# A change to a kernel

A Trainium2 kernel in raw Bass. Each change is traced through the code before it is run; then its result is given, and at the end why.

## The inputs

From the reference program:

~~~python
kernel_name = 'mk_conv_preact_d2_conv_nchw384_r2_38612b'
~~~

The reference program's inputs, by name, type and shape:

~~~text
x: float32 [4, 192, 32, 32]
L0_conv_ln_w: float32 [48]
L0_conv_ln_b: float32 [48]
L0_conv_w_qkv: float32 [80, 48]
L0_conv_bn1_g: float32 [80]
L0_conv_bn1_b: float32 [80]
L0_conv_bn1_m: float32 [80]
L0_conv_bn1_v: float32 [80]
L0_conv_w_proj: float32 [192, 192]
L0_conv_bn2_g: float32 [192]
L0_conv_bn2_b: float32 [192]
L0_conv_bn2_m: float32 [192]
L0_conv_bn2_v: float32 [192]
L1_conv_temperature: float32 [8, 1, 1]
L1_conv_qkv_w: float32 [576, 192]
L1_conv_proj_w: float32 [192, 192]
L1_conv_proj_b: float32 [192]
L1_conv_dw1_w: float32 [192, 192, 1, 1]
L1_conv_dw1_b: float32 [192]
L1_conv_dw2_w: float32 [192, 1, 3, 3]
L1_conv_dw2_b: float32 [192]
L1_conv_cp_in_w: float32 [32, 192, 1, 1]
L1_conv_cp_in_b: float32 [32]
L1_conv_ci1_w: float32 [32, 32, 1, 1]
L1_conv_ci1_b: float32 [32]
L1_conv_ci2a_w: float32 [32, 1, 3, 3]
L1_conv_ci2a_b: float32 [32]
L1_conv_ci2b_w: float32 [32, 1, 7, 7]
L1_conv_ci2b_b: float32 [32]
L1_conv_ci2c_w: float32 [32, 32, 1, 1]
L1_conv_ci2c_b: float32 [32]
L1_conv_cp_out_w: float32 [192, 32, 1, 1]
L1_conv_cp_out_b: float32 [192]
L1_conv_sp_in_w: float32 [96, 192, 1, 1]
L1_conv_sp_in_b: float32 [96]
L1_conv_sp_dw_w: float32 [96, 1, 3, 3]
L1_conv_sp_dw_b: float32 [96]
L1_conv_sp_out_w: float32 [192, 48, 1, 1]
L1_conv_sp_out_b: float32 [192]
~~~

## The kernel

This version passes the check below. Parts that the changes do not touch are left out, as marked.

~~~python
from contextlib import ExitStack
import numpy as np
import concourse.bass as bass
from concourse import mybir
F32 = mybir.dt.float32
F32R = mybir.dt.float32r
ALU = mybir.AluOpType
ACT = mybir.ActivationFunctionType
AX_X = mybir.AxisListType.X
B, C, HH, WW = 4, 192, 32, 32
N = HH * WW
P = 128
CH = C // 2
GROUP = C // 32
PD, QK = 48, 16
QKV = 2 * QK + PD
NKT = N // P
HB = N // 2
QB = N // 4
C6 = C // 6
# ... lines 21 to 25 left out
SP2 = 64
SPN = SP2 + PD
CB = C - P
# ... lines 29 to 59 left out
SLOT1, TURN1 = (0, 1, 1, 1), (0, 0, 1, 2)
SLOTF, TURNF = (0, 0, 0, 0), (0, 1, 2, 3)
SLOT2, TURN2 = (0, 0, 0, 1), (0, 1, 2, 0)
# ... lines 63 to 67 left out
    def of(self, b):
        return self.sems[self.slot[b]]
class Tiles:
    pass
def build(nc, x, params, out):
    with ExitStack() as ctx:
        def sb(name, shape, dt=F32, on=ctx):
            return on.enter_context(nc.sbuf_tensor(name, shape, dt))
# ... lines 76 to 82 left out
        def chain1(name, *counts):
            return chain(name, SLOT1, TURN1, counts)
        def chainf(name, *counts):
            return chain(name, SLOTF, TURNF, counts)
        def chain2(name, *counts):
            return chain(name, SLOT2, TURN2, counts)
# ... lines 89 to 94 left out
        def par(name):
            parts, off, cols = AT[name]
            return wt[0:parts, off:off + cols]
# ... lines 98 to 102 left out
        ident, ones = par("ident"), par("ones")
# ... lines 104 to 118 left out
        v1w = sb("v1w", [SPN + 1, 2, PD + 1])
        gav = sb("gav", [P, 2, 2, P])
# ... lines 121 to 135 left out
        wq = sb("wq", [P, 2, 2 * C])
        wspi = sb("wspi", [P, 2, SPN])
        wspoB = sb("wspoB", [SPN, 2, CB])
        wpr = sb("wpr", [P, 2, C])
        wp2 = sb("wp2", [P, C])
        wp2B = sb("wp2B", [P, 2 * P])
        wc1 = sb("wc1", [P, C])
        wc1B = sb("wc1B", [P, 2 * P])
        wph = sb("wph", [P, C])
        wphB = sb("wphB", [P, 2 * P])
# ... lines 146 to 180 left out
        def front_tiles():
            t = Tiles()
            t.xT = sb("xT", [P, NKT, C])
            t.prd = t.xT[:].rearrange("p t c -> p (t c)")[:, 0:4 * C].rearrange("p (v c) -> p v c", v=2)
            t.gram = sb("gram", [P, 2, C])
            t.tu = sb("tu", [P, 2, 2 * C])
# ... lines 187 to 193 stand in the diff
            t.ssum = sb("ssum", [CH, 2])
            t.srec = sb("srec", [CH, 2])
# ... lines 196 to 227 left out
        one, back = [], []
        with ExitStack() as early:
            one.append(block1_tiles(0, early))
        front = front_tiles()
# ... lines 232 to 237 left out
        front.cpA = sb("cpA", [P, PW, PW])
        front.cpB = sb("cpB", [P, BH, PW])
        pair = [pair_tiles(i) for i in range(2)]
# ... lines 241 to 243 left out
        one[0].scoreT_ps, one[1].scoreT_ps = psR, psA
        one[0].cen_ps, one[1].cen_ps = psR[:, 0:HB], psA[:, 0:HB]
        one[0].row_ps, one[1].row_ps = psR[:, HB:N], psO
        one[0].max_ps, one[1].max_ps = psR, psA
        one[0].den_ps, one[1].den_ps = psR[:, 0:HB], psA[:, 0:HB]
        one[0].y_ps, one[1].y_ps = psR, psA
        one[0].yB_ps, one[1].yB_ps = psS, psO
        one[0].gm_ps, one[1].gm_ps = (psS, psS), (psO, psO)
        one[0].o_ps, one[1].o_ps = psS, psO
        back[0].R = [psR[:, 0:HB], psR[:, HB:N], psS[:]]
        back[1].R = [psA[:, 0:HB], psA[:, HB:N], psO[:]]
        TAIL = (2, 0, 1)
# ... lines 256 to 259 left out
        s_zf = sem("front_borders_zeroed")
# ... lines 261 to 267 left out
        s_su, s_su2 = sem("setup_vector_steps"), sem("setup2_vector_steps")
# ... lines 269 to 275 stand in the diff
        gst1, gmm1 = chain1("block1_out_stats", 6, 4)
        xa_s, sq_s, rb_s, qk_s, qm_s, ex_s, oc_s = chain1("block1_scalar_steps", 2, 1, 1, 2, 2, NKT, 1)
        xm_s, = chain1("relu_normed", 2)
# ... lines 279 to 285 stand in the diff
        (tpa_s, t4_s, ue_s, gt_s, ae_s) = chain2("back_scalar_steps", 2, 1, 4, 2, 3)
        rn_s, = chainf("inverse_norms", 1)
        tpd_s, = chain2("t_shifted_copies", 32)
        ud_s, = chain2("ci2a_shifted_copies", 48)
        X_s, = chainf("normed2", 2)
        c1_s, = chainf("conv1_products", 2)
        spi_s, spo_s = chain2("spatial_products", 2, 2)
# ... lines 293 to 303 left out
        def rows(n):
            return slice(n * CB, (n + 1) * CB)
        def packed(g):
            return slice(g * SP2, g * SP2 + 2 + 3 * QK)
# ... lines 308 to 314 stand in the diff
            def twice(src):
                return src.unsqueeze(0).broadcast_to([2] + list(src.shape))
# ... lines 317 to 321 left out
            def load_x(b):
                xb = x[b].rearrange("h c n -> (h c) n")
                sp.dma_start(wide(xs[b]), xb[0:P, :]).then_inc(x_in[b][0], 16)
                for n in range(2):
                    sp.dma_start(xs[b][rows(n), 2, :], xb[P:C, n * HB:(n + 1) * HB]).then_inc(x_in[b][1], 16)
# ... lines 327 to 330 left out
            def load_biases():
# ... lines 332 to 335 left out
                sp.dma_start(bcp[:],
                             bias.unsqueeze(0).broadcast_to([4, C6, 1])).then_inc(s_w3, 16)
# ... lines 338 to 351 left out
            def store(c):
# ... lines 353 to 357 left out
                for n in range(2):
                    sp.dma_start(ob[P:C, n * HB:(n + 1) * HB], xs[c][rows(n), 2, :]).then_inc(s_out[c], 16)
# ... lines 360 to 380 left out
                sp.wait_ge(s_out[b], 16 * 4)
# ... lines 382 to 387 stand in the diff
                mm(psA[0:QKV, 0:PD + 1], par("wqkvT"), lnmat[:], start=True, stop=True).then_inc(s_pe, 1)
# ... lines 389 to 400 left out
            def setup2():
# ... lines 402 to 404 left out
                wv, wd = par2("wv"), par2("wdw1T")
# ... lines 406 to 411 left out
                mm(psA[:, N - 8:N - 7], par("ci2cT_rep"), par("b_ci2b"), start=True, stop=True).then_inc(s_pe, 1)
            def setup2_proj():
                pe.wait_ge(s_su2, 6)
# ... lines 415 to 423 left out
            def group_means(i, b):
                s, ps = stats[i][b], one[SLOT1[b]].gm_ps[i]
# ... lines 426 to 429 left out
                    pe.wait_ge(*gmm[1](b - 1, 1))
# ... lines 431 to 451 stand in the diff
                    for n in range(2):
                        last = mm(ps[rows(n), t * P:(t + 1) * P],
                                  s.rT[:, 2 * t + n:2 * t + n + 1].broadcast_to([P, SP2]), ident,
                                  start=True, stop=True)
                return last
            def rstd_rows(b):
                s = one[SLOT1[b]]
                pe.wait_ge(*rT_s(b, 1))
                spread(s, s.row_ps).then_inc(rbp_s.of(b), 1)
            def q_product(b):
                s = one[SLOT1[b]]
                pe.wait_ge(*xn_s(b, 1))
                if b == 1:
                    pe.wait_ge(*nm_s(0, NKT))
# ... lines 466 to 469 left out
            def k_product(b):
                s = one[SLOT1[b]]
                pe.wait_ge(*xn_s(b, 1))
                if b == 1:
                    pe.wait_ge(s_su2, 7)
# ... lines 475 to 478 left out
            def v_product(b):
# ... lines 480 to 482 left out
                if b >= 2:
# ... lines 484 to 491 stand in the diff
                if j == 0:
# ... lines 493 to 509 left out
            def max_rows(b):
                s = one[SLOT1[b]]
                pe.wait_ge(*nm_s(b, NKT + 3))
# ... lines 513 to 515 left out
            def scores_t(b, t):
# ... lines 517 to 521 left out
                ps = s.scoreT_ps
# ... lines 523 to 526 left out
            def pv(b, t):
# ... lines 528 to 531 left out
                for n in range(2):
                    last = mm(s.o_ps[rows(n), :], s.vt[:, t, :], s.pT[t % 2][:, n * HB:(n + 1) * HB],
                              start=(t == 0), stop=(t == NKT - 1))
                last.then_inc(pvd_s.of(b), 1)
            def denominators(b):
# ... lines 537 to 564 stand in the diff
                    pe.wait_ge(s_su2, 8)
                    pe.wait_ge(*nm_s(1, NKT))
                else:
                    pe.wait_ge(*mce_s(c - 1, 3))
# ... lines 569 to 584 stand in the diff
                    last = nc.tensor.transpose(front.F[(1, 0, 1)[k]][:, j * P:(j + 1) * P], pair[c % 2].X[:, k, j * P:(j + 1) * P], ident)
                last.then_inc(xtp_s.of(c), 1)
# ... lines 587 to 593 stand in the diff
                              start=(k < 2), stop=(k >= NKT - 2))
                last.then_inc(gp_s.of(c), 1)
# ... lines 596 to 602 stand in the diff
                last.then_inc(tup_s.of(c), 1)
            def head_scores(c):
# ... lines 605 to 624 stand in the diff
                for h in range(2):
                    last = nc.tensor.transpose(front.F[1][0:CH, h * CH:(h + 1) * CH], front.se[:, h, :], ident[0:CH, 0:CH])
                last.then_inc(at_s.of(c), 1)
            def attn_weights(c):
# ... lines 629 to 638 stand in the diff
                                  start=True, stop=True)
                last.then_inc(mp_s.of(c), 1)
            def t_weights(c):
# ... lines 642 to 648 stand in the diff
                                  start=(h == 0), stop=(h == 1))
                last.then_inc(mp_s.of(c), 1)
            def t_product(c):
                t = back[SLOT2[c]]
                pe.wait_ge(s_zb[SLOT2[c]], n_zb)
                if TURN2[c]:
                    pe.wait_ge(*oo_s(c - 1, 3))
                pe.wait_ge(*mte_s(c, 4))
# ... lines 657 to 660 left out
                for q in range(4):
                    last = mm(t.R[0][q * C6:(q + 1) * C6, 0:QB], pair[c % 2].wmc[:, 1 + q // 2, :],
                              pair[c % 2].X[:, 2, (q % 2) * QB:(q % 2 + 1) * QB], start=False, stop=True)
                last.then_inc(tt_s.of(c), 1)
# ... lines 665 to 671 stand in the diff
                pe.wait_ge(*tpd_s(c, 32))
                w = par("w_ci2a").rearrange("p (y o) -> p y o", y=3)
# ... lines 674 to 678 left out
                last.then_inc(ca_s.of(c), 1)
            def ci2b(c, dy):
# ... lines 681 to 692 left out
                if dy == 6:
                    last.then_inc(cb_s.of(c), 1)
            def map_mean(c):
# ... lines 696 to 716 stand in the diff
                for n in range(2):
                    p = slice(n * SP2, n * SP2 + PD)
                    last = mm(t.R[1 + n], par2("w_spo")[p, n, 0:P], t.gmul[p, :], start=True, stop=True)
                last.then_inc(spo_s.of(c), 1)
# ... lines 721 to 735 stand in the diff
                           start=False, stop=False, skip_group_check=True)
                for n in range(2):
# ... lines 738 to 771 stand in the diff
                mm(bank[:, 0:QB], ident, wt[:, 0:QB], start=True, stop=True)
# ... lines 773 to 873 left out
            scores_t(1, 2)
# ... lines 875 to 881 stand in the diff
            scores_t(1, 5)
# ... lines 883 to 886 left out
            scores_t(1, 7)
# ... lines 888 to 899 stand in the diff
            fill_first()
# ... lines 901 to 918 left out
            norms(0)
# ... lines 920 to 936 stand in the diff
            transpose_x(1, 1)
# ... lines 938 to 974 left out
            pv(2, 7)
# ... lines 976 to 997 stand in the diff
            ci1_product(1)
# ... lines 999 to 1021 left out
            map_mean(1)
# ... lines 1023 to 1030 stand in the diff
            pv(3, 0)
            scores_t(3, 2)
# ... lines 1033 to 1041 left out
            scores_t(3, 7)
            pv(3, 6)
# ... lines 1044 to 1055 stand in the diff
            fill_last()
            fill_last()
# ... lines 1058 to 1062 left out
            fill_last()
            attn_weights(2)
# ... lines 1065 to 1072 stand in the diff
            ci2a(2)
            gram_x(3)
# ... lines 1075 to 1081 left out
            sp_out_a(2)
            ci2b(2, 4)
# ... lines 1084 to 1090 stand in the diff
            map_mean(2)
            t_product(3)
# ... lines 1093 to 1100 left out
            fill_end()
            fill_end()
# ... lines 1103 to 1112 stand in the diff
            ci2b(3, 3)
            ci2b(3, 4)
            sp_out_a(3)
            ci2b(3, 5)
            ci2b(3, 6)
            map_mean(3)
# ... lines 1119 to 1128 stand in the diff
            def setup_zeros():
                v.memset(gav[:], 0.0).then_inc(s_mem, 1)
                v.memset(wl[:], 0.0).then_inc(s_mem, 1)
                v.memset(one[0].xa[:], 0.0).then_inc(s_mem, 1)
# ... lines 1133 to 1137 left out
            def setup_ln():
                dve.wait_ge(s_w1, 16)
                v.tensor_scalar(var1[:], bn1[:, 3:4], EPS, None, ALU.add).then_inc(s_su, 1)
                v.tensor_scalar(lnmat[:, 0:PD], ident[0:PD, 0:PD], par("ln_w"), None, ALU.mult).then_inc(s_ln, 1)
# ... lines 1142 to 1268 left out
            def group_stats(i, b):
                s, g, ps = stats[i][b], gmm[i], one[SLOT1[b]].gm_ps[i]
# ... lines 1271 to 1320 left out
            def split_max(b):
                s = one[SLOT1[b]]
                dve.wait_ge(*nm_s(b, NKT))
# ... lines 1324 to 1328 left out
                dve.wait_ge(*nm_s(b, NKT + 2))
                v.tensor_tensor(s.nmr[:, :, 1], s.nm[:], s.nmr[:, :, 0].bitcast(F32), ALU.subtract).then_inc(nm_s.of(b), 1)
            def inverse_denominators(b):
                s = one[SLOT1[b]]
                dve.wait_ge(*dn_s(b, 1))
                v.reciprocal(s.rT[:], s.den_ps[:, 0:NKT]).then_inc(dr_s.of(b), 1)
            def attn_relu(b):
                s = one[SLOT1[b]]
                dve.wait_ge(*db_s(b, 1))
                dve.wait_ge(*xm_s(b, 2))
                for n in range(2):
                    p = slice(n * SP2, n * SP2 + PD)
                    v.scalar_tensor_tensor(s.xm[0:PD, n, :], s.osb[p, :], 0.0, s.row_ps[p, :],
# ... lines 1342 to 1348 stand in the diff
                else:
                    v.scalar_tensor_tensor(xs[b][:, 2, :], s.yB_ps[:, 0:HB], bias2[:, 1:2], xs[b][:, 2, :],
                                           ALU.add, ALU.add).then_inc(x2_s.of(b), 1)
            def normed(c):
# ... lines 1353 to 1359 stand in the diff
                dve.wait_ge(*gp_s(c, k + 1))
                v.tensor_copy(front.gram[:, k, :], front.F[k][:, 0:C]).then_inc(ge_s.of(c), 1)
            def times_w(c):
                dve.wait_ge(*tue_s(c, 2))
                v.tensor_tensor(front.prd, front.tu[:], wq[:], ALU.mult).then_inc(prd_s.of(c), 1)
            def clamp_norms(c):
                dve.wait_ge(*kn_s(c, 1))
                v.tensor_scalar(front.nrm[:], front.F[1][0:CH, 0:4], 1e-24, None, ALU.max).then_inc(nrm_s.of(c), 1)
            def inverse_norms(c):
# ... lines 1369 to 1372 left out
                v.tensor_tensor(front.rq[:], front.rn[:, 0:2], par("temp"), ALU.mult).then_inc(sm_s.of(c), 1)
            def scaled_scores(c):
# ... lines 1375 to 1384 left out
                v.tensor_reduce(front.smx[:], front.dk[:], AX_X, ALU.max, negate=True).then_inc(sm_s.of(c), 1)
# ... lines 1386 to 1458 left out
            def gate_attended(c, k):
                t = back[SLOT2[c]]
                dve.wait_ge(*ae_s(c, k + 1))
# ... lines 1462 to 1464 left out
            def merge(c, k):
# ... lines 1466 to 1468 left out
                dve.wait_ge(*uu_s(c, k + 1))
                v.scalar_tensor_tensor(t.uu[:, k, :], pair[c % 2].cx[:, k, :], t.gate2[:, k // 2:k // 2 + 1], t.uu[:, k, :],
# ... lines 1471 to 1477 stand in the diff
            setup_ln()
# ... lines 1479 to 1810 left out
        def _(act):
            a = nc.scalar.activation
            ID = ACT.Identity
            def load_small():
                act.wait_ge(s_mem, 1)
                act.dma_start(gav[0:CH, 0, 0, 0:CH], dram("gavg")[0:CH, 0:CH]).then_inc(s_gav, 16)
# ... lines 1817 to 1819 left out
                act.dma_start(rawb[:], params[P - CH:CH, off:off + cols].unsqueeze(0).broadcast_to([2, CB, cols])).then_inc(s_vec, 16)
                act.dma_start(bn2h[:].rearrange("p f h -> p (f h)"), dram("bn2")[0:CH, :]).then_inc(s_vec, 16)
            def setup_ln():
                act.wait_ge(s_w1, 16)
                a(lnmat[:, PD:PD + 1], par("ln_b"), ID).then_inc(s_ln, 1)
            def zero(o, done):
# ... lines 1826 to 1828 left out
                a(o, one_col.broadcast_to(list(o.shape)), ID, scale=0.0).then_inc(done, 1)
            def zero_front(k):
                e = PW - 1
                if k == 0:
# ... lines 1833 to 1839 stand in the diff
                up = t.up[:].rearrange("p (y x) -> p y x", x=UW)
# ... lines 1841 to 1856 left out
            def squares(b):
                s = one[SLOT1[b]]
                act.wait_ge(*xc_s(b, 1))
                a(s.sq[:], s.cen_ps[0:SPN, :], ACT.Square).then_inc(sq_s.of(b), 1)
# ... lines 1861 to 1879 left out
            def max_copy(b):
                s = one[SLOT1[b]]
                act.wait_ge(*tm_s(b, 1))
                for g in range(2):
                    a(s.qs[g * SP2:g * SP2 + 2, :], s.max_ps[0:2, g * HB:(g + 1) * HB], ACT.Copy).then_inc(qm_s.of(b), 1)
            def exps(b, t):
                s = one[SLOT1[b]]
                act.wait_ge(*st_s(b, t + 1))
                if t >= 2:
                    act.wait_ge(*pvd_s(b, t - 1))
                a(s.pT[t % 2][:], s.scoreT_ps[:], ACT.Exp).then_inc(ex_s.of(b), 1)
            def attn_out(b):
                s = one[SLOT1[b]]
                act.wait_ge(*pvd_s(b, NKT))
                a(s.osb[:], s.o_ps[:], ACT.Copy).then_inc(oc_s.of(b), 1)
            def normed2(c):
# ... lines 1896 to 1902 stand in the diff
                    act.wait_ge(*cv_s(c - 1, 16))
                act.wait_ge(*c1_s(c, k // 2 + 1))
                img = front.F[k % 2].rearrange("p (y x) -> p y x", x=WW)
# ... lines 1906 to 1909 left out
                a(front.cpB[0:CB, 17:18, 1:1 + WW], img[CB:P, 0:1, :], ID, bias=bdw1[CB:P, 1:2]).then_inc(ce_s.of(c), 1)
                a(front.cpB[CB:P, 0:1, 1:1 + WW], img[0:CB, 15:16, :], ID, bias=bdw1[0:CB, 1:2]).then_inc(ce_s.of(c), 1)
            def conv2_first(c, k):
                if c >= 2:
                    act.wait_ge(*zz_s(c - 2, 3))
# ... lines 1915 to 1918 left out
            def copy_xT(c, k):
                act.wait_ge(*xtp_s(c, k + 1))
                ps = front.F[(1, 0, 1)[k]]
# ... lines 1922 to 1927 left out
                a(o, i, ACT.Copy).then_inc(xte_s.of(c), 1)
            def copy_tu(c, k):
                act.wait_ge(*tup_s(c, k + 1))
                a(front.tu[:, k, :], front.F[k][:, 0:2 * C], ACT.Copy).then_inc(tue_s.of(c), 1)
            def copy_k_norms(c):
                act.wait_ge(*kr_s(c, 1))
                a(front.rk[:], front.F[1][0:CH, 0:2 * CH].rearrange("p (h c) -> p h c", h=2), ACT.Copy).then_inc(rk_s.of(c), 1)
            def head_exps(c):
                act.wait_ge(*sm_s(c, 5))
                for h in range(2):
                    a(front.se[:, h, :], front.dk[:, h, :], ACT.Exp, bias=front.smx[:, h:h + 1],
# ... lines 1939 to 1945 stand in the diff
                a(pair[c % 2].wmtB[:, 0:P], front.F[1][:, C:C + P], ACT.Copy).then_inc(mte_s.of(c), 1)
                for n in range(2):
                    a(pair[c % 2].wmtB[rows(n), P + n * CB:P + (n + 1) * CB], front.F[1][rows(n), C + P:2 * C],
                      ACT.Copy).then_inc(mte_s.of(c), 1)
            def pad_t(c):
                t = back[SLOT2[c]]
                act.wait_ge(*tt_s(c, 1))
                img = t.tp[:].rearrange("p (y x) -> p y x", x=PW)
                for q in range(2):
                    p = slice(q * C6, (q + 1) * C6)
                    a(img[0:C6, 1 + 8 * q:9 + 8 * q, 1:1 + WW],
                      t.R[0][p, 0:QB].rearrange("p (y x) -> p y x", x=WW), ID, bias=bcp[p, :]).then_inc(tpa_s.of(c), 1)
            def copy_t(c):
                t = back[SLOT2[c]]
                act.wait_ge(*tt_s(c, 1))
                act.wait_ge(*tpc_s(c, 2))
                a(t.t4[:], t.R[0][:, 0:QB], ID, bias=bcp[:], accum_out=t.tsum[:]).then_inc(t4_s.of(c), 1)
            def pad_ci2a(c):
                t = back[SLOT2[c]]
                act.wait_ge(*ca_s(c, 1))
                img = t.up[:].rearrange("p (y x) -> p y x", x=UW)
                for q in range(4):
                    p0 = q * C6
                    a(img[0:C6, 9 + 8 * q:17 + 8 * q, 9:9 + WW],
                      t.R[0][p0:p0 + C6, 0:QB].rearrange("p (y x) -> p y x", x=WW), ID,
                      bias=par("b_ci2a")[p0:p0 + C6, :]).then_inc(ue_s.of(c), 1)
            def channel_gate(c):
                t = back[SLOT2[c]]
                act.wait_ge(*cm_s(c, 1))
# ... lines 1975 to 1977 left out
            def pad_sp(c, n):
                t = back[SLOT2[c]]
                act.wait_ge(*spi_s(c, n + 1))
                a(t.spp[:, 1 + 16 * n:17 + 16 * n, 1:1 + WW],
                  t.R[1 + n][0:SPN, :].rearrange("p (y x) -> p y x", x=WW), ID,
                  bias=par("b_spi")).then_inc(spe_s.of(c), 1)
            def sp_first(c):
                t = back[SLOT2[c]]
                act.wait_ge(*spe_s(c, 2))
                a(t.dd[:].rearrange("p (y x) -> p y x", x=WW), t.spp[:, 0:HH, 0:WW], ID, bias=par("b_spdw"),
                  scale=par("w_spdw")[:, 0:1]).then_inc(df_s.of(c), 1)
            def gelu(c, n):
                t = back[SLOT2[c]]
                act.wait_ge(*dv_s(c, 8))
                a(t.gl[SP2:SPN, n * HB:(n + 1) * HB], t.dd[0:PD, n * HB:(n + 1) * HB], ACT.Gelu).then_inc(gl_s.of(c), 1)
            def spatial_tanh(c, k):
                t = back[SLOT2[c]]
                act.wait_ge(*spo_s(c, k // 2 + 1))
                a(t.th[:, k, :], t.R[(1, 2, 1)[k]], ACT.Tanh, scale=0.5,
# ... lines 1997 to 2003 stand in the diff
            zero_front(0)
# ... lines 2005 to 2042 left out
            zero_back(0, 3)
# ... lines 2044 to 2049 stand in the diff
            attn_out(1)
            zero_back(0, 4)
# ... lines 2052 to 2269 left out
def constants():
# ... lines 2271 to 2273 left out
    center, mean_rows = np.zeros((SPN, SPN)), np.zeros((SPN, 2))
    pick_den, pick_one = np.zeros((SPN + 1, 2)), np.zeros((SPN + 1, 1))
    pick_one[SPN] = 1.0
    for n in range(2):
        rows = slice(n * SP2, n * SP2 + PD)
        center[rows, rows] = np.eye(PD) - 1.0 / PD
        mean_rows[rows, n] = 1.0 / PD
# ... lines 2281 to 2286 left out
def pack(p):
# ... lines 2288 to 2307 left out
    blocks = {
# ... lines 2309 to 2317 left out
        "w_ci1": np.tile(l1["ci1_w"][:, :, 0, 0].T, (4, 4)), "b_ci1": np.tile(l1["ci1_b"], 4)[:, None],
# ... lines 2319 to 2347 left out
~~~

## The check

Each version is built for the chip and then run in the instruction-level simulator with its race detector on. The run must end, and the outputs must be finite and agree with the reference within bounds. A version can fail by a data race, a semaphore race, a deadlock, NaN or inf, wrong values, a read of memory that it has not written, or a refusal by the build. The simulator fills memory that was never written with NaN and refuses most reads of bytes that still belong to an earlier tile.

## Change 1, to the kernel above

~~~diff
--- before.py
+++ after.py
@@ -187,7 +187,8 @@
             t.dk = sb("dk", [CH, 2, CH])
             t.rk = sb("rk", [CH, 2, CH])
             t.se = sb("se", [CH, 2, CH])
-            t.attT = sb("attT", [CH, 2, CH])
+            t.att = sb("attT", [CH, 2 * CH + CB // 2])
+            t.attT = t.att[:, 0:2 * CH].rearrange("p (h c) -> p h c", h=2)
             t.wma = sb("wma", [CH, 2, C])
             t.rq = sb("rq", [CH, 2])
             t.smx = sb("smx", [CH, 2])
@@ -269,7 +270,8 @@
         x_in = [[sem(f"x_in_{h}_{b}") for h in range(2)] for b in range(B)]
         gav0, xc_s, var_s, rbp_s, qkp_s, mx_s, tm_s = chain1("block1_products", 1, 1, 1, 1, 3, NKT, 1)
         st_s, = chain1("scores_t", NKT)
-        pvd_s, dn_s, db_s, y_s, gav1 = chain1("attention_products", NKT, 1, 1, 2, 1)
+        pvd_s, dn_s, db_s, y_s, gav1 = chain1("attention_products", NKT, 1, 1, 1, 1)
+        yb_s, = chain1("last_channels_out", 1)
         gst0, = chain1("channel_stats", 6)
         gmm0, pv_s, xn_s, ql_s, vt_s, nm_s, dr_s, xo_s = chain1("block1_vector_steps", 4, 1, 1, 2, 1, NKT + 3, 1, 2)
         x2_s, = chain1("block1_out", 2)
@@ -279,7 +281,9 @@
         grr0, rT_s, grr1 = chain1("block1_rstd", 1, 1, 1)
         gst, gav_s, gmm, grr = (gst0, gst1), (gav0, gav1), (gmm0, gmm1), (grr0, grr1)
         (xtp_s, gp_s, tup_s, sc_s, kn_s, kr_s, at_s, mp_s) = chainf("front_products", 3, 2, 2, 1, 1, 1, 1, 3)
-        (tt_s, cip_s, ca_s, cb_s, cm_s, ap_s, op_s) = chain2("back_products", 1, 1, 1, 1, 1, 2, 2)
+        (tt_s, cip_s, ca_s, cb_s, cm_s, ap_s, op_s) = chain2("back_products", 1, 1, 1, 1, 1, 1, 1)
+        apb_s, = chain2("attended_last_channels", 1)
+        opb_s, = chain2("proj2_last_channels", 1)
         (ge_s, prd_s, nrm_s, dk_s, sm_s, mae_s, mce_s) = chainf("front_vector_steps", 2, 1, 1, 2, 8, 1, 3)
         (tpc_s, ci_s, pr_s, g2_s, uu_s, zz_s, oo_s) = chain2("back_vector_steps", 2, 5, 1, 1, 3, 3, 3)
         (xte_s, tue_s, rk_s, se_s, ate_s, mte_s) = chainf("front_scalar_steps", 3, 2, 1, 2, 1, 4)
@@ -308,7 +312,7 @@
         def thirds(t):
             return t.rearrange("p (g r) -> p g r", g=2)[:, :, 2:2 + 3 * QK].rearrange("p g (j c) -> p g j c", j=3)
         n_vec, n_w3 = 16 * 4, 16 * 12
-        n_zf, n_zb = 8, 9
+        n_zf, n_zb = 9, 9
         block = ctx.enter_context(nc.Block())
         @block.sync
         def _(sp):
@@ -382,6 +386,12 @@
         @block.tensor
         def _(pe):
             mm = nc.tensor.matmul
+            def columns(o, w, x, start=True, stop=True):
+                half = o.shape[0] // 2
+                for j in range(2):
+                    p = slice(j * half, (j + 1) * half) if o.shape[0] == P else slice(j * SP2, min((j + 1) * SP2, o.shape[0]))
+                    last = mm(o[p], w[:, p], x, start=start, stop=stop, skip_group_check=True)
+                return last
             def setup_ln():
                 pe.wait_ge(s_w1, 16)
                 pe.wait_ge(s_ln, 2)
@@ -431,21 +441,20 @@
                 pe.wait_ge(*gst[i](b, 6))
                 o = ps[:, 0:24].rearrange("p (v s k) -> p v s k", v=2, s=2)
                 for v in range(2):
-                    mm(o[:, v, :, 0:4], gav[:, 0, v, :], s.mv[:, :, 0:4], start=True, stop=True)
-                    last = mm(o[:, v, :, 4:6], gav[:, 1, v, :], s.mv[:, :, 4:6], start=True, stop=True)
+                    columns(o[:, v, :, 0:4], gav[:, 0, v, :], s.mv[:, :, 0:4])
+                    last = columns(o[:, v, :, 4:6], gav[:, 1, v, :], s.mv[:, :, 4:6])
                 last.then_inc(gav_s[i].of(b), 1)
             def center(b):
                 s = one[SLOT1[b]]
                 pe.wait_ge(*xa_s(b, 2))
                 if b == 1:
                     pe.wait_ge(*ql_s(0, 2))
-                mm(s.cen_ps[0:SPN, :], par("center"), s.xa[:], start=True, stop=True).then_inc(xc_s.of(b), 1)
+                columns(s.cen_ps[0:SPN, :], par("center"), s.xa[:]).then_inc(xc_s.of(b), 1)
             def pixel_var(b):
                 s = one[SLOT1[b]]
                 pe.wait_ge(*sq_s(b, 1))
                 for t in range(4):
-                    last = mm(s.row_ps[:, 2 * t:2 * t + 2], s.sq[:, t * P:(t + 1) * P], par("mean_rows"),
-                              start=True, stop=True)
+                    last = columns(s.row_ps[:, 2 * t:2 * t + 2], s.sq[:, t * P:(t + 1) * P], par("mean_rows"))
                 last.then_inc(var_s.of(b), 1)
             def spread(s, ps):
                 for t in range(4):
@@ -484,8 +493,8 @@
                     pe.wait_ge(*ql_s(b, 1))
                 w = 2 * (PD + 1)
                 for t in range(4):
-                    last = mm(s.o_ps[:, t * w:(t + 1) * w], s.xn[:, t * P:(t + 1) * P],
-                              v1w[:].rearrange("p n c -> p (n c)"), start=True, stop=True)
+                    last = columns(s.o_ps[:, t * w:(t + 1) * w], s.xn[:, t * P:(t + 1) * P],
+                                   v1w[:].rearrange("p n c -> p (n c)"))
                 last.then_inc(qkp_s.of(b), 1)
             def score_rows(b, j):
                 s = one[SLOT1[b]]
@@ -537,28 +546,33 @@
                 s = one[SLOT1[b]]
                 pe.wait_ge(*oc_s(b, 1))
                 for t in range(4):
-                    last = mm(s.den_ps[:, 2 * t:2 * t + 2], s.osb[0:SPN + 1, t * P:(t + 1) * P], par("pick_den"),
-                              start=True, stop=True)
+                    last = columns(s.den_ps[:, 2 * t:2 * t + 2], s.osb[0:SPN + 1, t * P:(t + 1) * P], par("pick_den"))
                 last.then_inc(dn_s.of(b), 1)
             def denominator_rows(b):
                 s = one[SLOT1[b]]
                 pe.wait_ge(*dr_s(b, 1))
                 spread(s, s.row_ps).then_inc(db_s.of(b), 1)
-            def proj1(b):
+            def proj1_a(b):
                 s = one[SLOT1[b]]
                 if b == 0:
                     pe.wait_ge(s_su2, 7)
                 pe.wait_ge(*xo_s(b, 2))
                 for n in range(2):
-                    mm(s.y_ps[:, n * HB:(n + 1) * HB], wp2[:, 0:P], s.xm[:, n, :], start=True, stop=False)
+                    columns(s.y_ps[:, n * HB:(n + 1) * HB], wp2[:, 0:P], s.xm[:, n, :], stop=False)
+            def proj1_last(b):
+                s = one[SLOT1[b]]
+                if b == 0:
+                    pe.wait_ge(s_su2, 7)
+                pe.wait_ge(*xo_s(b, 2))
+                for n in range(2):
+                    mm(s.yB_ps[rows(n), :], wp2[:, P:C], s.xm[:, n, :], start=True, stop=False, skip_group_check=True)
+                columns(s.yB_ps[:, 0:HB], wp2B[:, P:2 * P], s.xm[:, 2, :], start=False).then_inc(yb_s.of(b), 1)
+            def proj1_b(b):
+                s = one[SLOT1[b]]
                 for n in range(2):
                     last = mm(s.y_ps[:, n * HB:(n + 1) * HB], wp2B[rows(n), 0:P], s.xm[rows(n), 2, :],
-                              start=False, stop=True)
+                              start=False, stop=True, skip_group_check=True)
                 last.then_inc(y_s.of(b), 1)
-                for n in range(2):
-                    mm(s.yB_ps[rows(n), :], wp2[:, P:C], s.xm[:, n, :], start=True, stop=False, skip_group_check=True)
-                mm(s.yB_ps[:], wp2B[:, P:2 * P], s.xm[:, 2, :], start=False, stop=True,
-                   skip_group_check=True).then_inc(y_s.of(b), 1)
             def conv1_a(c):
                 if c == 0:
                     pe.wait_ge(s_zf, n_zf)
@@ -569,16 +583,17 @@
                     pe.wait_ge(*mte_s(c - 1, 4))
                 pe.wait_ge(*X_s(c, 2))
                 for n in range(2):
-                    mm(front.F[n], wc1[:, 0:P], pair[c % 2].X[:, n, :], start=True, stop=False)
-                for n in range(2):
-                    last = mm(front.F[n], wc1B[rows(n), 0:P], pair[c % 2].X[rows(n), 2, :], start=False, stop=True)
+                    columns(front.F[n], wc1[:, 0:P], pair[c % 2].X[:, n, :], stop=False)
+            def conv1_b(c):
+                for n in range(2):
+                    last = mm(front.F[n], wc1B[rows(n), 0:P], pair[c % 2].X[rows(n), 2, :], start=False, stop=True,
+                              skip_group_check=True)
                 last.then_inc(c1_s.of(c), 1)
-            def conv1_b(c):
+            def conv1_last(c):
                 pe.wait_ge(*ce_s(c, 1))
                 for n in range(2):
                     mm(front.F[0][rows(n), :], wc1[:, P:C], pair[c % 2].X[:, n, :], start=True, stop=False, skip_group_check=True)
-                mm(front.F[0], wc1B[:, P:2 * P], pair[c % 2].X[:, 2, :], start=False, stop=True,
-                   skip_group_check=True).then_inc(c1_s.of(c), 1)
+                columns(front.F[0], wc1B[:, P:2 * P], pair[c % 2].X[:, 2, :], start=False).then_inc(c1_s.of(c), 1)
             def transpose_x(c, k):
                 pe.wait_ge(*(ce_s(c, 2), ce_s(c, 5), xte_s(c, 1))[k])
                 for j in range(4):
@@ -587,7 +602,7 @@
             def gram_x(c):
                 pe.wait_ge(*xte_s(c, 3))
                 for k in range(NKT):
-                    last = mm(front.F[0][:, 0:C], front.xT[:, k, 0:P], front.xT[:, k, :], start=(k == 0), stop=(k == NKT - 1))
+                    last = columns(front.F[0][:, 0:C], front.xT[:, k, 0:P], front.xT[:, k, :], k == 0, k == NKT - 1)
                 last.then_inc(gp_s.of(c), 1)
                 for k in range(NKT):
                     last = mm(front.F[1][rows(k % 2), 0:C], front.xT[:, k, P:C], front.xT[:, k, :],
@@ -596,7 +611,7 @@
             def gram_w(c):
                 pe.wait_ge(*ge_s(c, 2))
                 for k in range(2):
-                    last = mm(front.F[0][:, 0:2 * C], front.gram[:, k, 0:P], wq[:, k, :], start=(k == 0), stop=(k == 1))
+                    last = columns(front.F[0][:, 0:2 * C], front.gram[:, k, 0:P], wq[:, k, :], k == 0, k == 1)
                 last.then_inc(tup_s.of(c), 1)
                 for k in range(2):
                     last = mm(front.F[1][rows(k), 0:2 * C], front.gram[:, k, P:C], wq[:, k, :], start=True, stop=True)
@@ -605,20 +620,23 @@
                 pe.wait_ge(*tue_s(c, 2))
                 for h in range(2):
                     for k in range(2):
-                        last = mm(front.F[0][0:CH, h * CH:(h + 1) * CH], front.tu[:, k, h * CH:(h + 1) * CH],
-                                  wq[:, k, C + h * CH:C + (h + 1) * CH], start=(k == 0), stop=(k == 1))
+                        last = columns(front.F[0][:, h * CH:(h + 1) * CH], front.tu[:, k, h * CH:h * CH + P],
+                                       wq[:, k, C + h * CH:C + (h + 1) * CH], k == 0, k == 1)
                 last.then_inc(sc_s.of(c), 1)
             def norms(c):
                 pe.wait_ge(*prd_s(c, 1))
+                flat = front.xT[:].rearrange("p t c -> p (t c)")
                 for k in range(4):
                     for v in range(2):
-                        last = mm(front.F[1][0:CH, k:k + 1], front.prd[:, v, k * CH:(k + 1) * CH], ones[:, 0:1],
-                                  start=(v == 0), stop=(v == 1))
+                        o = 2 * C * v + k * CH
+                        last = columns(front.F[1][:, k:k + 1], flat[:, o:o + P], ones[:, 0:1], v == 0, v == 1)
                 last.then_inc(kn_s.of(c), 1)
             def k_norm_rows(c):
                 pe.wait_ge(*dk_s(c, 2))
                 for h in range(2):
-                    last = mm(front.F[1][0:CH, h * CH:(h + 1) * CH], ones[0:CH, :], front.dk[:, h, :], start=True, stop=True)
+                    for j in range(2):
+                        last = mm(front.F[1][rows(j), h * CH:(h + 1) * CH], ones[0:CH, 0:SP2], front.dk[:, h, :],
+                                  start=True, stop=True)
                 last.then_inc(kr_s.of(c), 1)
             def transpose_attn(c):
                 pe.wait_ge(*sm_s(c, 8))
@@ -629,10 +647,10 @@
                 pe.wait_ge(*ate_s(c, 1))
                 wv = par2("wv")
                 for h in range(2):
-                    last = mm(front.F[0][0:CH, h * C:(h + 1) * C], front.attT[:, h, :], wv[:, h, :], start=True, stop=True)
+                    last = columns(front.F[0][:, h * C:(h + 1) * C], front.att[:, h * CH:h * CH + P], wv[:, h, :])
                 last.then_inc(mp_s.of(c), 1)
                 for h in range(2):
-                    mm(front.F[1][:, h * CH:(h + 1) * CH], wv[:, h, 0:P], front.attT[:, h, :], start=True, stop=True)
+                    columns(front.F[1][:, h * CH:(h + 1) * CH], wv[:, h, 0:P], front.attT[:, h, :])
                 for n in range(2):
                     for h in range(2):
                         last = mm(front.F[1][rows(n), C + h * CH:C + (h + 1) * CH], wv[:, h, P:C], front.attT[:, h, :],
@@ -642,7 +660,7 @@
                 pe.wait_ge(*mae_s(c, 1))
                 wcp = par2("wcpT")
                 for h in range(2):
-                    mm(front.F[0][:, 0:C6], front.wma[:, h, 0:P], wcp[:, h, :], start=(h == 0), stop=(h == 1))
+                    columns(front.F[0][:, 0:C6], front.wma[:, h, 0:P], wcp[:, h, :], h == 0, h == 1)
                 for n in range(2):
                     for h in range(2):
                         last = mm(front.F[0][rows(n), C6:2 * C6], front.wma[:, h, P:C], wcp[:, h, :],
@@ -665,7 +683,7 @@
             def ci1_product(c):
                 t = back[SLOT2[c]]
                 pe.wait_ge(*t4_s(c, 1))
-                mm(t.R[0][:, 0:1], par("w_ci1"), t.tsum[:], start=True, stop=True).then_inc(cip_s.of(c), 1)
+                columns(t.R[0][:, 0:1], par("w_ci1"), t.tsum[:]).then_inc(cip_s.of(c), 1)
             def ci2a(c):
                 t = back[SLOT2[c]]
                 pe.wait_ge(*ci_s(c, 1))
@@ -696,21 +714,23 @@
                 t = back[SLOT2[c]]
                 pe.wait_ge(*pr_s(c, 1))
                 pe.wait_ge(*ci_s(c, 5))
-                mm(t.R[0][:, 0:1], t.wco[:, 2, 0:P], t.psm[:], start=True, stop=True)
+                columns(t.R[0][:, 0:1], t.wco[:, 2, 0:P], t.psm[:])
                 for n in range(2):
                     last = mm(t.R[0][rows(n), 1:2], t.wco[:, 2, P:C], t.psm[:], start=True, stop=True)
                 last.then_inc(cm_s.of(c), 1)
-            def sp_in(c):
+            def sp_in_a(c):
                 t = back[SLOT2[c]]
                 pe.wait_ge(s_zb[SLOT2[c]], n_zb)
                 if TURN2[c]:
                     pe.wait_ge(*oo_s(c - 1, 3))
                 pe.wait_ge(*cv_s(c, 16))
                 for n in range(2):
-                    mm(t.R[1 + n][0:SPN, :], wspi[:, 0, :], pair[c % 2].cx[:, n, :], start=True, stop=False)
+                    columns(t.R[1 + n][0:SPN, :], wspi[:, 0, :], pair[c % 2].cx[:, n, :], stop=False)
+            def sp_in_b(c):
+                t = back[SLOT2[c]]
                 for n in range(2):
                     mm(t.R[1 + n][0:SPN, :], wspi[rows(n), 1, :], pair[c % 2].cx[rows(n), 2, :],
-                       start=False, stop=True).then_inc(spi_s.of(c), 1)
+                       start=False, stop=True, skip_group_check=True).then_inc(spi_s.of(c), 1)
             def sp_out_a(c):
                 t = back[SLOT2[c]]
                 pe.wait_ge(*gu_s(c, 2))
@@ -721,15 +741,17 @@
             def sp_out_b(c):
                 t = back[SLOT2[c]]
                 pe.wait_ge(*th_s(c, 1))
-                mm(t.R[1], wspoB[:].rearrange("p n c -> p (n c)"), t.gmul[:],
-                   start=True, stop=True).then_inc(spo_s.of(c), 1)
+                columns(t.R[1], wspoB[:].rearrange("p n c -> p (n c)"), t.gmul[:]).then_inc(spo_s.of(c), 1)
             def attended_a(c):
                 t = back[SLOT2[c]]
                 pe.wait_ge(*mte_s(c, 4))
                 pe.wait_ge(*gt_s(c, 2))
                 pe.wait_ge(*th_s(c, 2))
                 for n in range(2):
-                    mm(t.R[TAIL[n]], pair[c % 2].wmt[:, 0:P], pair[c % 2].X[:, n, :], start=True, stop=False, skip_group_check=True)
+                    columns(t.R[TAIL[n]], pair[c % 2].wmt[:, 0:P], pair[c % 2].X[:, n, :], stop=False)
+            def attended_b(c):
+                t = back[SLOT2[c]]
+                pe.wait_ge(*pr_s(c, 1))
                 for odd in range(2):
                     for n in range(2):
                         mm(t.R[TAIL[n]][:, odd * QB:(odd + 1) * QB], t.wco[rows(n), odd, 0:P], t.pr4[rows(n), :],
@@ -738,34 +760,42 @@
                     last = mm(t.R[TAIL[n]], pair[c % 2].wmtB[rows(n), 0:P], pair[c % 2].X[rows(n), 2, :], start=False, stop=True,
                               skip_group_check=True)
                 last.then_inc(ap_s.of(c), 1)
-            def attended_b(c):
-                t = back[SLOT2[c]]
+            def attended_last(c):
+                t = back[SLOT2[c]]
+                pe.wait_ge(*mte_s(c, 4))
                 pe.wait_ge(*th_s(c, 3))
                 ps = t.R[TAIL[2]]
                 for n in range(2):
                     mm(ps[rows(n), :], pair[c % 2].wmt[:, P:C], pair[c % 2].X[:, n, :], start=True, stop=False, skip_group_check=True)
+                columns(ps, pair[c % 2].wmtB[:, P:2 * P], pair[c % 2].X[:, 2, :], False, False)
+            def attended_last_b(c):
+                t = back[SLOT2[c]]
+                pe.wait_ge(*pr_s(c, 1))
+                ps = t.R[TAIL[2]]
                 for odd in range(2):
                     for n in range(2):
-                        mm(ps[rows(n), odd * QB:(odd + 1) * QB], t.wco[rows(n), odd, P:C], t.pr4[rows(n), :],
-                           start=False, stop=False, skip_group_check=True)
-                mm(ps, pair[c % 2].wmtB[:, P:2 * P], pair[c % 2].X[:, 2, :], start=False, stop=True,
-                   skip_group_check=True).then_inc(ap_s.of(c), 1)
+                        last = mm(ps[rows(n), odd * QB:(odd + 1) * QB], t.wco[rows(n), odd, P:C], t.pr4[rows(n), :],
+                                  start=False, stop=(odd == 1), skip_group_check=True)
+                last.then_inc(apb_s.of(c), 1)
             def proj2_a(c):
                 t = back[SLOT2[c]]
                 pe.wait_ge(*zz_s(c, 3))
                 pe.wait_ge(*ae_s(c, 3))
                 for n in range(2):
-                    mm(t.R[TAIL[n]], wph[:, 0:P], t.uu[:, n, :], start=True, stop=False)
-                for n in range(2):
-                    last = mm(t.R[TAIL[n]], wphB[rows(n), 0:P], t.uu[rows(n), 2, :], start=False, stop=True)
+                    columns(t.R[TAIL[n]], wph[:, 0:P], t.uu[:, n, :], stop=False)
+            def proj2_b(c):
+                t = back[SLOT2[c]]
+                for n in range(2):
+                    last = mm(t.R[TAIL[n]], wphB[rows(n), 0:P], t.uu[rows(n), 2, :], start=False, stop=True, skip_group_check=True)
                 last.then_inc(op_s.of(c), 1)
-            def proj2_b(c):
-                t = back[SLOT2[c]]
+            def proj2_last(c):
+                t = back[SLOT2[c]]
+                pe.wait_ge(*zz_s(c, 3))
+                pe.wait_ge(*ae_s(c, 3))
                 ps = t.R[TAIL[2]]
                 for n in range(2):
                     mm(ps[rows(n), :], wph[:, P:C], t.uu[:, n, :], start=True, stop=False, skip_group_check=True)
-                mm(ps, wphB[:, P:2 * P], t.uu[:, 2, :], start=False, stop=True,
-                   skip_group_check=True).then_inc(op_s.of(c), 1)
+                columns(ps, wphB[:, P:2 * P], t.uu[:, 2, :], False).then_inc(opb_s.of(c), 1)
             def keep_warm():
                 mm(psB[:, HB:N][:, 0:QB], ident, wt[:, 0:QB], start=True, stop=True)
             def fill(bank):
@@ -875,7 +905,9 @@
             denominator_rows(0)
             pv(1, 1)
             scores_t(1, 3)
-            proj1(0)
+            proj1_a(0)
+            proj1_b(0)
+            proj1_last(0)
             pv(1, 2)
             scores_t(1, 4)
             pv(1, 3)
@@ -888,12 +920,15 @@
             pv(1, 6)
             pv(1, 7)
             conv1_a(0)
+            conv1_b(0)
             denominators(1)
-            conv1_b(0)
+            conv1_last(0)
             denominator_rows(1)
             transpose_x(0, 0)
             transpose_x(0, 1)
-            proj1(1)
+            proj1_a(1)
+            proj1_b(1)
+            proj1_last(1)
             transpose_x(0, 2)
             gram_x(0)
             fill_first()
@@ -920,17 +955,19 @@
             rstd_rows(2)
             k_norm_rows(0)
             q_product(2)
-            sp_in(0)
+            sp_in_a(0)
+            sp_in_b(0)
             transpose_attn(0)
             attn_weights(0)
             t_weights(0)
             k_product(2)
             v_product(2)
             conv1_a(1)
+            conv1_b(1)
             score_rows(2, 0)
             t_product(0)
             score_rows(2, 1)
-            conv1_b(1)
+            conv1_last(1)
             score_rows(2, 2)
             transpose_x(1, 0)
             score_rows(2, 3)
@@ -976,22 +1013,29 @@
             sp_out_b(0)
             denominators(2)
             attended_a(0)
+            attended_b(0)
             denominator_rows(2)
-            attended_b(0)
-            proj1(2)
+            attended_last(0)
+            attended_last_b(0)
+            proj1_a(2)
+            proj1_b(2)
+            proj1_last(2)
             transpose_attn(1)
             proj2_a(0)
             proj2_b(0)
+            proj2_last(0)
             group_means(1, 2)
             attn_weights(1)
             group_means(0, 3)
             t_weights(1)
-            sp_in(1)
+            sp_in_a(1)
+            sp_in_b(1)
             center(3)
             t_product(1)
             conv1_a(2)
+            conv1_b(2)
             pixel_var(3)
-            conv1_b(2)
+            conv1_last(2)
             rstd_rows(3)
             transpose_x(2, 0)
             transpose_x(2, 1)
@@ -1023,8 +1067,10 @@
             sp_out_b(1)
             score_rows(3, 7)
             attended_a(1)
+            attended_b(1)
             max_rows(3)
-            attended_b(1)
+            attended_last(1)
+            attended_last_b(1)
             scores_t(3, 0)
             norms(2)
             scores_t(3, 1)
@@ -1044,12 +1090,16 @@
             k_norm_rows(2)
             pv(3, 7)
             proj2_a(1)
+            proj2_b(1)
             denominators(3)
             denominator_rows(3)
-            proj2_b(1)
-            proj1(3)
+            proj2_last(1)
+            proj1_a(3)
+            proj1_b(3)
+            proj1_last(3)
             transpose_attn(2)
-            sp_in(2)
+            sp_in_a(2)
+            sp_in_b(2)
             group_means(1, 3)
             fill_last()
             fill_last()
@@ -1065,8 +1115,9 @@
             t_weights(2)
             t_product(2)
             conv1_a(3)
+            conv1_b(3)
             ci1_product(2)
-            conv1_b(3)
+            conv1_last(3)
             transpose_x(3, 0)
             transpose_x(3, 1)
             transpose_x(3, 2)
@@ -1084,7 +1135,8 @@
             ci2b(2, 5)
             ci2b(2, 6)
             k_norm_rows(3)
-            sp_in(3)
+            sp_in_a(3)
+            sp_in_b(3)
             transpose_attn(3)
             attn_weights(3)
             t_weights(3)
@@ -1103,10 +1155,12 @@
             fill_end()
             fill_end()
             attended_a(2)
+            attended_b(2)
             ci1_product(3)
             ci2a(3)
             sp_out_b(2)
-            attended_b(2)
+            attended_last(2)
+            attended_last_b(2)
             ci2b(3, 0)
             ci2b(3, 1)
             ci2b(3, 2)
@@ -1119,10 +1173,14 @@
             sp_out_b(3)
             attended_a(3)
             attended_b(3)
+            attended_last(3)
+            attended_last_b(3)
             proj2_a(2)
             proj2_b(2)
+            proj2_last(2)
             proj2_a(3)
             proj2_b(3)
+            proj2_last(3)
         @block.vector
         def _(dve):
             v = nc.vector
@@ -1342,7 +1400,7 @@
                                            ALU.max, ALU.mult).then_inc(xo_s.of(b), 1)
             def block1_out(b, k):
                 s = one[SLOT1[b]]
-                dve.wait_ge(*y_s(b, k + 1))
+                dve.wait_ge(*(y_s, yb_s)[k](b, 1))
                 if k == 0:
                     v.scalar_tensor_tensor(wide(xs[b]), s.y_ps[:], bias2[:, 0:1], wide(xs[b]),
                                            ALU.add, ALU.add).then_inc(x2_s.of(b), 1)
@@ -1353,7 +1411,7 @@
                 s = stats[1][c]
                 dve.wait_ge(*gmm[1](c, 4))
                 if c >= 2:
-                    dve.wait_ge(*ap_s(c - 2, 2))
+                    dve.wait_ge(*ap_s(c - 2, 1))
                 v.tensor_scalar(wide(pair[c % 2].X), wide(xs[c]), s.gr[:, 0:1], s.gb[:, 0:1],
                                 ALU.mult, ALU.add).then_inc(X_s.of(c), 1)
             def gram_copy(c, k):
@@ -1471,7 +1529,7 @@
                                        ALU.mult, ALU.add).then_inc(zz_s.of(c), 1)
             def result(c, k):
                 t = back[SLOT2[c]]
-                dve.wait_ge(*op_s(c, k // 2 + 1))
+                dve.wait_ge(*(op_s, opb_s)[k // 2](c, 1))
                 v.scalar_tensor_tensor(xs[c][:, k, :], t.R[TAIL[k]], b_pr[:, k // 2, :], xs[c][:, k, :],
                                        ALU.add, ALU.add).then_inc(oo_s.of(c), 1)
             setup_zeros()
@@ -1833,7 +1891,8 @@
                     act.wait_ge(s_w1, 16)
                 zero((front.cpA[:, 0:PW:e, :], front.cpA[:, 1:e, 0:PW:e],
                       front.cpB[:, 0:BH:BH - 1, :], front.cpB[:, 1:BH - 1, 0:PW:e],
-                      pair[0].wmtB[:, P:2 * P], pair[1].wmtB[:, P:2 * P], pair[0].wmc[:], pair[1].wmc[:])[k], s_zf)
+                      pair[0].wmtB[:, P:2 * P], pair[1].wmtB[:, P:2 * P], pair[0].wmc[:], pair[1].wmc[:],
+                      front.att[:, 2 * CH:])[k], s_zf)
             def zero_back(i, k):
                 t = back[i]
                 tp = t.tp[:].rearrange("p (y x) -> p y x", x=PW)
@@ -1896,7 +1955,7 @@
                 s = stats[1][c]
                 act.wait_ge(*gmm[1](c, 4))
                 if c >= 2:
-                    act.wait_ge(*ap_s(c - 2, 2))
+                    act.wait_ge(*apb_s(c - 2, 1))
                 a(pair[c % 2].X[:, 2, :], xs[c][:, 2, :], ID, bias=s.gb[:, 1:2], scale=s.gr[:, 1:2]).then_inc(X_s.of(c), 1)
             def pad_conv1(c, k):
                 if c and k == 0:
@@ -1939,7 +1998,7 @@
                       accum_out=front.ssum[:, h:h + 1]).then_inc(se_s.of(c), 1)
             def copy_attT(c):
                 act.wait_ge(*at_s(c, 1))
-                a(front.attT[:], front.F[1][0:CH, 0:2 * CH].rearrange("p (h c) -> p h c", h=2), ACT.Copy).then_inc(ate_s.of(c), 1)
+                a(front.attT, front.F[1][0:CH, 0:2 * CH].rearrange("p (h c) -> p h c", h=2), ACT.Copy).then_inc(ate_s.of(c), 1)
             def copy_wmt(c):
                 act.wait_ge(*mp_s(c, 2))
                 a(pair[c % 2].wmt[:], front.F[1][:, 0:C], ACT.Copy).then_inc(mte_s.of(c), 1)
@@ -1997,7 +2056,7 @@
                   bias=hbias[:, k // 2, 0:1]).then_inc(th_s.of(c), 1)
             def attended_bias(c, k):
                 t = back[SLOT2[c]]
-                act.wait_ge(*ap_s(c, k // 2 + 1))
+                act.wait_ge(*(ap_s, apb_s)[k // 2](c, 1))
                 a(t.uu[:, k, :], t.R[TAIL[k]], ID, bias=b_cp[:, k // 2, :]).then_inc(ae_s.of(c), 1)
             load_small()
             setup_ln()
@@ -2044,6 +2103,7 @@
             exps(1, 4)
             exps(1, 5)
             zero_front(7)
+            zero_front(8)
             exps(1, 6)
             exps(1, 7)
             normed2(0)
~~~

### Trace

1. Hunks in order.
- `front_tiles`: `att` is [96, 224] (192 + 32 columns) and `attT` is a view of columns 0:192.
- Chains: `y_s`, `ap_s`, `op_s` drop to count 1; `yb_s`, `apb_s`, `opb_s` are new chains of 1. `n_zf` goes from 8 to 9.
- `columns` splits one matmul by output partitions. It is used in group means, centre, variance, v, denominators, proj1, conv1, gram, scores, norms, attention, t weights, ci1, map mean, sp_in/out, attended, proj2.
- `head_scores`, `norms` and `attn_weights` now use 128-column weights; `k_norm_rows` uses two 64-column halves.
- proj1, conv1, sp_in, attended and proj2 are split into more functions, and the call list follows.
- DVE and ACT waits are renamed; `zero_front(8)` is added.

2. `columns` shapes. For `o.shape[0] == P` the slices are 0:64 and 64:128. For `SPN` = 112 they are 0:64 and 64:112. `par("center")` is [112, 112] and `wspi[:, 0, :]` is [128, 112]. `wspoB` flattens to [112, 128], and `w_ci1` is a 32-square tiled (4, 4), so 128 wide. Every output starts at partition 0 or 64, both legal column tiles.

3. Does splitting upset the written-bits? The Trainium skill, on PSUM, says a starting matmul clears bits for its bank only on the quadrants it writes. A 64-wide half owns quadrants 0-1 or 2-3, and 64:112 owns 2-3. In `gram_x`, k=0 starts both halves, k=1..6 add, and k=7 stops. In `proj1_last` the two `rows(n)` starts cover all four quadrants before `columns(..., start=False)` adds. In `head_scores`, h=1's start clears bits after h=0 has completed, and data stays. The sums are unchanged.

4. Widened score weights. `front.tu[:, k, h * CH:h * CH + P]` reads 0:128 and 96:224 of 384 columns. `copy_tu` writes all 384 for each k. Output rows 96:128 of F[0] are extra; the earlier reader of those rows, `copy_tu(c, 0)`, is covered by `pe.wait_ge(*tue_s(c, 2))`.

5. `norms`: `o = 2 * C * v + k * CH`. First trip k=0, v=0 reads 0:128; k=2, v=0 reads 192:320; last k=3, v=1 reads 672:800. `prd` ends at 768, so 768:800 is raw `xT` (t=4, channels 0:32). Is it written? `gram_x` reads every t of `xT` after `xte_s(c, 3)`, in a run that passed. The result lands in rows 96:128 of F[1], while `clamp_norms` reads `front.F[1][0:CH, 0:4]`. Could `copy_xT(c + 1)` overwrite 768:800 during the read? It waits on `xtp_s(c + 1, ...)`, posted by transposes behind `norms(c)` on PE (`norms(0)` before `transpose_x(1, 0)`, `norms(2)` before `transpose_x(3, 0)`). For c=1 the norms line is left out, but `transpose_attn(1)` depends on its result and precedes `conv1_a(2)`. The skill says matmuls start and complete in program order, so those bytes are safe.

6. `k_norm_rows`: `ones[0:CH, 0:SP2]` gives 64 rows at 0 and at 64. The old form filled 96 rows from `ones[0:CH, :]`, so 64 columns exist. `copy_k_norms` reads rows 0:96, all covered.

7. `att` tail. `attn_weights` reads 0:128 and 96:224. Columns 0:192 come from `copy_attT`, behind `ate_s`. Columns 192:224 come only from `zero_front(8)`; its increment is the ninth on `s_zf`. PE waits `pe.wait_ge(s_zf, n_zf)` in `conv1_a(0)`, well before `attn_weights(0)`. For the count, tuple indices 0..8 give nine zeroings. Could that wait hang? ACT runs it right after `zero_front(7)` with no PE wait of its own, then `exps(1, 6)`; the `exps(1, 5)` ahead of it waits for PE's `scores_t(1, 5)` and `pv(1, 3)`, both issued before `conv1_a(0)`. The middle lines of `zero` are left out.

8. Does `att` share bytes with block 1's slot 0? `early` closes before `front_tiles()`, so it may well. Slot 0 serves only b=0. ACT reaches the zeroing after `exps(1, 5)`, which waits on `st_s(1, 6)`. PE posts that in `scores_t(1, 5)`, behind `proj1_last(0)`, whose `xo_s(0, 2)` wait follows the DVE writes of `xm`. Denominators, `osb` and `rT` of b=0 are earlier still. The late position is ordered. Tiles after `att` move up 128 bytes; the full total cannot be formed from printed lines.

9. Semaphore counts. attention_products posts 8 `pvd`, then `dn`, `db`, `y`, and `gav1`: `group_means(1, b)` follows proj1, so order holds and one `y` increment matches count 1. `yb_s` receives one from `proj1_last`, since `columns` returns its last matmul. `ap_s` comes from `attended_b` and `apb_s` from `attended_last_b`; `op_s` and `opb_s` likewise. `c1_s` still gets two, from `conv1_b` and `conv1_last`. `(ap_s, apb_s)[k // 2](c, 1)` picks ap, ap, apb for k=0,1,2; `result` does the same. `block1_out` picks by k=0,1.

10. Weakened wait: `normed(c)` now waits `ap_s(c - 2, 1)`, yet `attended_last(c - 2)` reads `pair[c % 2].X[:, n, :]` for n=0,1 after that increment. Can DVE overwrite X early? It also has `dve.wait_ge(*gmm[1](c, 4))`. For c=2, those values need `group_means(1, 2)`, which PE issues after `attended_last_b(0)` and `proj1_last(2)`. `gmm` depends on its `gav1` increment. For c=3, `group_means(1, 3)` lies after `attended_last_b(1)` likewise. In-order PE completion makes the old reads finished. `normed2` has `apb_s` as well as `gmm`. No unordered overwrite remains.

11. Attended tail order. `attended_last` starts R[1] with `rows(n)`, adds `wmtB` through `columns`, then `attended_last_b` adds both `odd` halves. `th_s(c, 3)` guards the bank, and `pr_s(c, 1)` was already met by `map_mean`. The odd=0 half, columns 0:256, never gets a stop=True. Does it matter? The skill says the last flag behaves as 0x0 with no observable effect, and all these calls skip the group check. How the builder treats an unclosed group is not stated. `apb_s` sits on the last matmul, so reads follow all adds.

12. Bank conflicts. `attended_bias(c, 0..1)` reads R[2] and R[0] while PE writes R[1], which is another bank. `proj2_a` and `proj2_last` both wait `ae_s(c, 3)`. The K=64 row tiles in `conv1_b`, `proj1_b`, `sp_in_b` and `proj2_b` go to different banks per n, as their `F[n]`, `y_ps` halves and `R` indices show.

13. Hidden uses of `y_s(b, 2)`, `ap_s(c, 2)` or `op_s(c, 2)` cannot be ruled out, but every printed one is converted. The call list keeps its PE order with each piece in place.

14. No fault was traced. The riskiest access is `attended_last` reading X after `ap_s`, closed by `dve.wait_ge(*gmm[1](c, 4))`; next is the `att` tail, closed by `pe.wait_ge(s_zf, n_zf)`. Residual doubt lies in the unclosed half group, the space total and the unseen lines. The version is expected to pass.

Verdict before the run: it passes the check (chance of passing: 82 in 100).

### Result

The version passed the check.

## Why change 1 passed

A near version read memory that it had not written, or went out of bounds:

~~~text
RuntimeError: Attempt to read data for sbuf tensor attT (id: 143) accessed memory that's potentially conflicting with
  - ks_0 (line 75, 
~~~

From that version to this one:

~~~diff
--- before.py
+++ after.py
@@ -313,5 +313,5 @@
             return t.rearrange("p (g r) -> p g r", g=2)[:, :, 2:2 + 3 * QK].rearrange("p g (j c) -> p g j c", j=3)
         n_vec, n_w3 = 16 * 4, 16 * 12
-        n_zf, n_zb = 8, 9
+        n_zf, n_zb = 9, 9
         block = ctx.enter_context(nc.Block())
         @block.sync
@@ -1892,5 +1892,6 @@
                 zero((front.cpA[:, 0:PW:e, :], front.cpA[:, 1:e, 0:PW:e],
                       front.cpB[:, 0:BH:BH - 1, :], front.cpB[:, 1:BH - 1, 0:PW:e],
-                      pair[0].wmtB[:, P:2 * P], pair[1].wmtB[:, P:2 * P], pair[0].wmc[:], pair[1].wmc[:])[k], s_zf)
+                      pair[0].wmtB[:, P:2 * P], pair[1].wmtB[:, P:2 * P], pair[0].wmc[:], pair[1].wmc[:],
+                      front.att[:, 2 * CH:])[k], s_zf)
             def zero_back(i, k):
                 t = back[i]
@@ -2103,4 +2104,5 @@
             exps(1, 5)
             zero_front(7)
+            zero_front(8)
             exps(1, 6)
             exps(1, 7)
~~~

It holds because every column of `att` is written before PE reads it. `front.att[:, h * CH:h * CH + P]` reads columns 0:128 and 96:224, while `copy_attT` writes only 0:192. The last 32 columns come from `front.att[:, 2 * CH:]`, zeroed once by `zero_front(8)`. No printed line writes them later, so they serve all four turns. `n_zf` = 9 makes `pe.wait_ge(s_zf, n_zf)` in `conv1_a(0)` cover that ninth zeroing, before `attn_weights(0)`.

The near version lacks exactly these three pieces. Its message says a read of `attT` met memory potentially conflicting with `ks_0`, so those bytes still belonged to an earlier tile. The reader is likely the h=1 matmul of `attn_weights`, since the message names no instruction. The deciding rule, that such a read is refused, comes from the check and the message.

By the Trainium skill's TensorE page, the array computes `lhsT.T @ rhs`, so the 32 extra weight columns feed only output rows 96:128. The old product never filled those rows. Stale bytes there would probably leave the used rows right on a chip (not run; the line that copies the product out is left out).

The placement is also safe: `zero_front(8)` follows `exps(1, 5)`, whose `st_s(1, 6)` PE posts after `proj1_last(0)`, late in batch 0's use of slot 0.

The trace in hindsight. The forecast was right. Steps 7 and 8 decided it: 192 + 32 = 224 columns, nine increments, and a zeroing placed after batch 0's use of slot 0. Step 8 only guessed that `att` "may well" share those bytes; the message confirms an overlap with `ks_0`. Step 14 ranked the `X` overwrite first and this tail second.

Recounted: 672:800 in step 5, 96:224 in steps 4 and 7, and the two `group_means(1, ...)` positions in step 10 all hold.

The result settles for the checker the unclosed odd=0 half of step 11, the space total of step 8 and the unseen waits of step 13. Steps 7, 8, 12 and 13 lean on left-out lines: the body of `zero`, the slot-0 tiles, the banks behind `F`, and other users of the shortened chains.

To carry over. When a matmul's weight slice is widened past what its copy writes, find who writes the extra columns, check that the wait count includes that write, and check that the write comes after any earlier tile's last use of those bytes.
